# A change to a kernel

A Trainium2 kernel in raw Bass. Each change is traced through the code before it is run; then its result is given, and at the end why.

## The inputs

From the reference program:

~~~python
kernel_name = 'mk_cond_resid_d1_seqx_r2_26c2ff'
_drawn_inputs = setup_inputs
def setup_inputs(seed: int=0):
    np.random.seed(seed)
    _w = jnp.asarray
    def _rec_inputs():
        import jax
        import jax.numpy as jnp
        _rk = jax.random.key(seed)
        x = -0.000125 + 0.9999 * jax.random.normal(jax.random.fold_in(_rk, 1), (32, 512, 512), jnp.float32)
        _lenS = 512 - jax.random.randint(jax.random.fold_in(_rk, 7), (32,), 0, max(1, 512 // 4) + 1, jnp.int32)
        _lenS2 = 512 - jax.random.randint(jax.random.fold_in(_rk, 8), (32,), 0, max(1, 512 // 4) + 1, jnp.int32)
        cond_1024 = -0.00493535 + 1.00056 * jax.random.normal(jax.random.fold_in(_rk, 11), (32, 512), jnp.float32)
        return (x, cond_1024)
    x, cond_1024 = _rec_inputs()
    def _L0_cond_setup():
        import jax, jax.numpy as jnp
        import numpy as np
        import math
        N, T, D, H = (64, 256, 512, 512)
        def lstm_forward(x, h0, Wx, Wh, b):
            Hd = h0.shape[1]
            xW = jnp.einsum('ntd,dg->ntg', x, Wx) + b
            c0 = jnp.zeros_like(h0)
            def step(carry, xw_t):
                prev_h, prev_c = carry
                a = xw_t + prev_h @ Wh
                i = jax.nn.sigmoid(a[:, :Hd])
                f = jax.nn.sigmoid(a[:, Hd:2 * Hd])
                o = jax.nn.sigmoid(a[:, 2 * Hd:3 * Hd])
                g = jnp.tanh(a[:, 3 * Hd:])
                next_c = f * prev_c + i * g
                next_h = o * jnp.tanh(next_c)
                return ((next_h, next_c), next_h)
            (_, _), hs = jax.lax.scan(step, (h0, c0), jnp.swapaxes(xW, 0, 1))
            return jnp.swapaxes(hs, 0, 1)
        key = jax.random.key(seed)
        k1, k2, k3, k4 = jax.random.split(key, 4)
        x = jax.random.normal(k1, (N, T, D), dtype=jnp.float32)
        h0 = jax.random.normal(k2, (N, H), dtype=jnp.float32)
        Wx = jax.random.normal(k3, (D, 4 * H), dtype=jnp.float32) / math.sqrt(D)
        Wh = jax.random.normal(k4, (H, 4 * H), dtype=jnp.float32) / math.sqrt(H)
        b = jnp.zeros((4 * H,), dtype=jnp.float32)
        return {'x': x, 'h0': h0, 'Wx': Wx, 'Wh': Wh, 'b': b}
    _L0_cond_all = _L0_cond_setup()
    _L0_cond_in = {k: v for k, v in _L0_cond_all.items() if k in ('Wx', 'Wh', 'b')}
    del _L0_cond_all
    return {'x': x, 'cond_1024': cond_1024, 'L0_cond_Wx': _L0_cond_in['Wx'], 'L0_cond_Wh': _L0_cond_in['Wh'], 'L0_cond_b': _L0_cond_in['b']}
def setup_inputs(seed=0):
    import zlib
    import numpy as np
    out = dict(_drawn_inputs(seed))
    spreads = {'L0_cond_b': (0.0, 0.1)}
    factors = {}
    for name, (base, spread) in spreads.items():
        noise = np.random.default_rng([zlib.crc32(name.encode()), seed]).standard_normal(out[name].shape)
        drawn = base * np.exp(spread * noise) if base else spread * noise
        out[name] = jnp.asarray(drawn.astype(out[name].dtype))
    for name, factor in factors.items():
        out[name] = (out[name] * factor).astype(out[name].dtype)
    return out
~~~

## The kernel

This version passes the check below.

~~~python
from contextlib import ExitStack
import numpy as np
import concourse.bass as bass
from concourse import mybir
F32 = mybir.dt.float32
F32R = mybir.dt.float32r
F16 = mybir.dt.float16
I32 = mybir.dt.int32
ALU = mybir.AluOpType
ACT = mybir.ActivationFunctionType
AX = mybir.AxisListType
def lstm_residual(nc, x, h0, Wx, Wh, bias, out):
    B, T, D = x.shape
    H = h0.shape[1]
    G = 4 * H
    P = 128
    NJ = H // P
    C = P
    NCH = D // P
    L = 32
    ZW = 4 * C
    TB = P // B
    NB = T // TB
    BODY = 2
    MANT = 23
    EXP_ONE = 127
    TOP = 14
    H_TOP = 12
    LOW_FIELD = EXP_ONE - 30
    ctx = ExitStack()
    with ctx:
        def sb(name, shape, dt=F32):
            return ctx.enter_context(nc.sbuf_tensor(name, shape, dt))
        def bank(name):
            return ctx.enter_context(nc.psum_tensor(name, [P, 512], F32))
        def sem(name):
            return ctx.enter_context(nc.semaphore(name))
        wx_hi = sb("wx_hi", [P, NCH, G], F16)
        wx_lo = sb("wx_lo", [P, NCH, G], F16)
        wh_hi = sb("wh_hi", [P, NCH, G], F16)
        wh_lo = sb("wh_lo", [P, NCH, G], F16)
        wx_raw = sb("wx_raw", [P, NCH, G])
        wh_raw = sb("wh_raw", [P, NCH, G])
        bias_bc = sb("bias_bc", [P, ZW])
        x_in = sb("x_in", [P, 2, TB, C])
        x_T = sb("x_T", [P, NCH, TB, B])
        x_hi = sb("x_hi", [P, 2, NCH, TB * B], F16)
        x_lo = sb("x_lo", [P, 2, NCH, TB * B], F16)
        x_scaled = sb("x_scaled", [P, NCH * TB * B])
        x_res = sb("x_res", [P, 2, TB, C])
        y = sb("y", [P, 2, TB, C])
        h0_in = sb("h0_in", [P, C])
        h0_T = sb("h0_T", [P, NCH, B])
        zx = sb("zx", [P, ZW])
        act = sb("act", [P, ZW])
        fc = sb("fc", [P, C])
        ig = sb("ig", [P, C])
        c = sb("c", [P, C])
        tanh_c = sb("tanh_c", [P, C])
        h32 = sb("h32", [P, 2, C])
        h_hi = sb("h_hi", [P, C], F16)
        h_lo = sb("h_lo", [P, C], F16)
        hT_hi = sb("hT_hi", [P, NCH, B], F16)
        hT_lo = sb("hT_lo", [P, NCH, B], F16)
        wmax4 = sb("wmax4", [P, 2, NCH])
        wmax = sb("wmax", [P, 2])
        wmax_all = sb("wmax_all", [P, 2])
        wfield = sb("wfield", [P, 2], I32)
        wfield_c = sb("wfield_c", [P, 2], I32)
        w_scale = sb("w_scale", [P, 2], I32)
        zs_of_x = sb("zs_of_x", [P, 1])
        zs_of_h = sb("zs_of_h", [P, 1])
        scale_mul = sb("scale_mul", [P, 3], I32)
        scale_add = sb("scale_add", [P, 3], I32)
        xmax = sb("xmax", [P, 1])
        xmax_all = sb("xmax_all", [P, 1])
        xfield = sb("xfield", [P, 1], I32)
        xfield_n = sb("xfield_n", [P, 1], I32)
        zs = sb("zs", [P, 1], I32)
        scales = sb("scales", [P, 2, 3], I32)
        Z = [bank(f"Z{s}") for s in range(TB)]
        wx_loaded = [sem(f"wx_loaded{ch}") for ch in range(NCH)]
        wh_loaded = [sem(f"wh_loaded{ch}") for ch in range(NCH)]
        bias_loaded = sem("bias_loaded")
        h0_loaded = sem("h0_loaded")
        x_loaded = [sem("x_loaded0"), sem("x_loaded1")]
        res_loaded = [sem("res_loaded0"), sem("res_loaded1")]
        y_stored = [sem("y_stored0"), sem("y_stored1")]
        wx_hi_cut = sem("wx_hi_cut")
        wx_lo_cut = sem("wx_lo_cut")
        wh_hi_cut = sem("wh_hi_cut")
        wh_lo_cut = sem("wh_lo_cut")
        wmax4_done = sem("wmax4_done")
        wmax_done = sem("wmax_done")
        wmax_shared = sem("wmax_shared")
        wfield_done = sem("wfield_done")
        wfield_c_done = sem("wfield_c_done")
        w_scale_done = sem("w_scale_done")
        tables_done = sem("tables_done")
        h0_turned = sem("h0_turned")
        c_cleared = sem("c_cleared")
        xmax_done = sem("xmax_done")
        xmax_shared = sem("xmax_shared")
        xfield_done = sem("xfield_done")
        xfield_n_done = sem("xfield_n_done")
        zs_done = sem("zs_done")
        scales_done = sem("scales_done")
        x_turned = sem("x_turned")
        x_scaled_done = sem("x_scaled_done")
        xmax_seen = sem("xmax_seen")
        scales_seen = sem("scales_seen")
        x_hi_cut = sem("x_hi_cut")
        x_lo_cut = sem("x_lo_cut")
        xpart_done = sem("xpart_done")
        z_done = sem("z_done")
        zx_done = sem("zx_done")
        sig_done = sem("sig_done")
        tanh_g_done = sem("tanh_g_done")
        ig_done = sem("ig_done")
        c_done = sem("c_done")
        tanh_c_done = sem("tanh_c_done")
        h_hi_done = sem("h_hi_done")
        hT_hi_done = sem("hT_hi_done")
        h32_done = sem("h32_done")
        h_lo_done = sem("h_lo_done")
        hT_lo_done = sem("hT_lo_done")
        y_done = sem("y_done")
        x_view = x.rearrange("b t (j c) -> j b t c", j=NJ)
        out_view = out.rearrange("b t (j c) -> j b t c", j=NJ)
        wx_view = Wx.rearrange("(j ch l) g -> ch j l g", j=NJ, ch=NCH)
        wh_view = Wh.rearrange("(j ch l) g -> ch j l g", j=NJ, ch=NCH)
        bias_view = bias.rearrange("(g j c) -> j g c", g=4, j=NJ)
        h0_view = h0.rearrange("b (j c) -> j b c", j=NJ)
        HC = C // 2
        def half(tile, a):
            return tile[:, a * HC:(a + 1) * HC]
        def half_gates(tile, a):
            return tile.rearrange("p (g a c) -> p a g c", g=4, a=2)[:, a]
        def by_tile(w):
            return w.rearrange("p (g j c) -> p j g c", g=4, j=NJ)
        def as_tiles(w):
            return w.rearrange("p (j g c) -> p j g c", g=4, j=NJ)
        def x_scale(r):
            return scales[:, r, 0:1].bitcast(F32)
        def h_scale(r):
            return scales[:, r, 1:2].bitcast(F32)
        def z_unscale(r):
            return scales[:, r, 2:3].bitcast(F32)
        def started(value):
            return not isinstance(value, int) or value > 0
        def run_blocks(engine, block):
            def body(i, static):
                for r in range(BODY):
                    n = i * BODY + r
                    block(i, n, r, (lambda k, n=n: n + k < NB) if static else (lambda k: True))
            last = NB // BODY
            body(0, True)
            with engine.Fori(1, last - 2) as i:
                body(i, False)
            body(last - 2, True)
            body(last - 1, True)
        block_ctx = ctx.enter_context(nc.Block())
        @block_ctx.sync
        def _(sp):
            def load_x(n, r):
                for j in range(NJ):
                    sp.dma_start(x_in[L * j:L * j + B, r], x_view[j, :, bass.ds(n * TB, TB), :]).then_inc(x_loaded[r], 16)
            def load_res(n, r):
                for j in range(NJ):
                    sp.dma_start(x_res[L * j:L * j + B, r], x_view[j, :, bass.ds(n * TB, TB), :]).then_inc(res_loaded[r], 16)
            load_x(0, 0)
            load_x(1, 1)
            for ch in range(NCH):
                for j in range(NJ):
                    sp.dma_start(wx_raw[L * j:L * j + L, ch], wx_view[ch, j]).then_inc(wx_loaded[ch], 16)
            for j in range(NJ):
                sp.dma_start(h0_in[L * j:L * j + B], h0_view[j]).then_inc(h0_loaded, 16)
            for ch in range(NCH):
                for j in range(NJ):
                    sp.dma_start(wh_raw[L * j:L * j + L, ch], wh_view[ch, j]).then_inc(wh_loaded[ch], 16)
            for j in range(NJ):
                sp.dma_start(bias_bc[L * j:L * j + B].rearrange("p (g c) -> p g c", g=4),
                             bias_view[j].partition_broadcast(B)).then_inc(bias_loaded, 16)
            load_res(0, 0)
            sp.wait_ge(x_turned, 1)
            load_x(2, 0)
            def block(i, n, r, has):
                if has(3):
                    sp.wait_ge(x_turned, n + 2)
                    load_x(n + 3, 1 - r)
                if has(1):
                    if started(n):
                        sp.wait_ge(y_done, n * TB)
                    load_res(n + 1, 1 - r)
                sp.wait_ge(y_done, n * TB + TB)
                for j in range(NJ):
                    sp.dma_start(out_view[j, :, bass.ds(n * TB, TB), :], y[L * j:L * j + B, r]).then_inc(y_stored[r], 16)
            run_blocks(sp, block)
            for r in range(2):
                sp.wait_ge(y_stored[r], 16 * NJ * (NB // 2))
        @block_ctx.tensor
        def _(pe):
            pe.wait_ge(x_turned, 1)
            for ch in range(NCH):
                pe.wait_ge(wx_loaded[ch], 16 * NJ)
                raw = by_tile(wx_raw[:, ch])
                for j in range(NJ):
                    nc.tensor.matmul(Z[0][L * j:L * j + B, :], x_T[:, ch, 0, :], raw[:, j],
                                     start=(ch == 0), stop=False)
            pe.wait_ge(h0_turned, 1)
            for ch in range(NCH):
                pe.wait_ge(wh_loaded[ch], 16 * NJ)
                raw = by_tile(wh_raw[:, ch])
                for j in range(NJ):
                    mm = nc.tensor.matmul(Z[0][L * j:L * j + B, :], h0_T[:, ch, :], raw[:, j],
                                          start=False, stop=(ch == NCH - 1))
            mm.then_inc(z_done, 1)
            def input_part(t, s, r):
                if isinstance(t, int) and t == 1:
                    pe.wait_ge(wx_hi_cut, NCH)
                    pe.wait_ge(wx_lo_cut, NCH)
                if started(t - TB):
                    pe.wait_ge(zx_done, 2 * (t - TB) + 2)
                for ch in range(NCH):
                    for k, (xp, wp) in enumerate(((x_hi, wx_hi), (x_hi, wx_lo), (x_lo, wx_hi))):
                        for j in range(NJ):
                            mm = nc.tensor.matmul(Z[s][L * j:L * j + B, :], xp[:, r, ch, s * B:(s + 1) * B],
                                                  wp[:, ch, j * ZW:(j + 1) * ZW],
                                                  start=(ch == 0 and k == 0), stop=False)
                mm.then_inc(xpart_done, 1)
            def recurrent_part(t, s):
                for part, ht in enumerate((hT_hi, hT_lo)):
                    for ch in range(NCH):
                        if part == 0 and ch % 2 == 0:
                            pe.wait_ge(hT_hi_done, 2 * t - 1 + ch // 2)
                        if part == 1 and ch == 0:
                            pe.wait_ge(hT_lo_done, t)
                        for w in ((wh_hi, wh_lo) if part == 0 else (wh_hi,)):
                            for j in range(NJ):
                                mm = nc.tensor.matmul(Z[s][L * j:L * j + B, :], ht[:, ch, :], w[:, ch, j * ZW:(j + 1) * ZW],
                                                      start=False, stop=(part == 1 and ch == NCH - 1))
                mm.then_inc(z_done, 1)
            def block(i, n, r, has):
                for s in range(TB):
                    t = n * TB + s
                    if isinstance(t, int) and t == 0:
                        pe.wait_ge(x_hi_cut, 1)
                        pe.wait_ge(x_lo_cut, 1)
                    if isinstance(t, int) and t == 1:
                        pe.wait_ge(wh_hi_cut, NCH)
                        pe.wait_ge(wh_lo_cut, NCH)
                    if started(t):
                        recurrent_part(t, s)
                    if s < TB - 1:
                        input_part(t + 1, s + 1, r)
                    elif has(1):
                        pe.wait_ge(x_hi_cut, n + 2)
                        pe.wait_ge(x_lo_cut, n + 2)
                        input_part(t + 1, 0, 1 - r)
            run_blocks(pe, block)
        @block_ctx.scalar
        def _(sc):
            def cut_x_hi(n, r, busy):
                sc.wait_ge(x_turned, n + 1)
                sc.wait_ge(scales_done, n + 1)
                if busy is not None:
                    sc.wait_ge(xpart_done, busy)
                nc.scalar.activation(x_hi[:, r], x_T[:, :, :, :].rearrange("p ch t b -> p ch (t b)"), ACT.Copy,
                                     scale=x_scale(r)).then_inc(x_hi_cut, 1)
            sc.wait_ge(w_scale_done, 1)
            for ch in range(NCH):
                nc.scalar.activation(as_tiles(wx_hi[:, ch]), by_tile(wx_raw[:, ch]), ACT.Copy,
                                     scale=w_scale[:, 0:1].bitcast(F32)).then_inc(wx_hi_cut, 1)
            sc.wait_ge(w_scale_done, 2)
            for ch in range(NCH):
                nc.scalar.activation(as_tiles(wh_hi[:, ch]), by_tile(wh_raw[:, ch]), ACT.Copy,
                                     scale=w_scale[:, 1:2].bitcast(F32)).then_inc(wh_hi_cut, 1)
                if ch == 0:
                    cut_x_hi(0, 0, None)
            def block(i, n, r, has):
                for s in range(TB):
                    t = n * TB + s
                    for a in range(2):
                        sc.wait_ge(zx_done, 2 * t + 1 + a)
                        nc.scalar.activation(half_gates(act, a)[:, 0:3], half_gates(zx, a)[:, 0:3],
                                             ACT.Sigmoid).then_inc(sig_done, 1)
                        nc.scalar.activation(half_gates(act, a)[:, 3], half_gates(zx, a)[:, 3],
                                             ACT.Tanh).then_inc(tanh_g_done, 1)
                    for a in range(2):
                        sc.wait_ge(c_done, 2 * t + 1 + a)
                        nc.scalar.activation(half(tanh_c, a), half(c, a), ACT.Tanh).then_inc(tanh_c_done, 1)
                    if has(1) and s == 1:
                        cut_x_hi(n + 1, 1 - r, n * TB - 1 if started(n) else None)
            run_blocks(sc, block)
        @block_ctx.vector
        def _(v):
            def turn_x(n, r, count):
                v.wait_ge(x_loaded[r], 16 * NJ * count)
                if started(n):
                    v.wait_ge(x_hi_cut, n)
                    v.wait_ge(x_lo_cut, n)
                nc.vector.transpose(x_T[:, :, :, :].rearrange("p ch t b -> p t ch b"),
                                    x_in[:, r].rearrange("p t (ch l) -> p t ch l", ch=NCH)).then_inc(x_turned, 1)
            def max_of_x(n, r, count):
                v.wait_ge(x_loaded[r], 16 * NJ * count)
                if started(n):
                    v.wait_ge(scales_done, n)
                nc.vector.tensor_reduce(xmax[:, :], x_in[:, r].rearrange("p t c -> p (t c)"), AX.X, ALU.max,
                                        apply_absolute_value=True).then_inc(xmax_done, 1)
            def scale_block(n, r):
                v.wait_ge(xmax_shared, n + 1)
                nc.vector.tensor_scalar(xfield[:, :], xmax_all[:, :].bitcast(I32), 255 << MANT, None,
                                        ALU.bitwise_and).then_inc(xfield_done, 1)
                v.wait_ge(xfield_done, n + 1)
                nc.vector.tensor_scalar(xfield_n[:, :], xfield[:, :], float(LOW_FIELD << MANT), -1.0,
                                        ALU.max, ALU.mult).then_inc(xfield_n_done, 1)
                v.wait_ge(xfield_n_done, n + 1)
                nc.vector.tensor_scalar(zs[:, :], xfield_n[:, :], zs_of_x[:, :], zs_of_h[:, :],
                                        ALU.add, ALU.min).then_inc(zs_done, 1)
                v.wait_ge(zs_done, n + 1)
                nc.vector.scalar_tensor_tensor(scales[:, r], scale_mul[:, :], zs[:, :], scale_add[:, :],
                                               ALU.mult, ALU.add).then_inc(scales_done, 1)
            def weight_scale(k):
                for ch in range(NCH):
                    v.wait_ge((wx_loaded, wh_loaded)[k][ch], 16 * NJ)
                    nc.vector.tensor_reduce(wmax4[:, k, ch:ch + 1], (wx_raw, wh_raw)[k][:, ch], AX.X, ALU.max,
                                            apply_absolute_value=True).then_inc(wmax4_done, 1)
                v.wait_ge(wmax4_done, NCH * (k + 1))
                nc.vector.tensor_reduce(wmax[:, k:k + 1], wmax4[:, k], AX.X, ALU.max).then_inc(wmax_done, 1)
                v.wait_ge(wmax_shared, k + 1)
                nc.vector.tensor_scalar(wfield[:, k:k + 1], wmax_all[:, k:k + 1].bitcast(I32), 255 << MANT, None,
                                        ALU.bitwise_and).then_inc(wfield_done, 1)
                v.wait_ge(wfield_done, k + 1)
                nc.vector.tensor_scalar(wfield_c[:, k:k + 1], wfield[:, k:k + 1], float(LOW_FIELD << MANT), None,
                                        ALU.max).then_inc(wfield_c_done, 1)
                v.wait_ge(wfield_c_done, k + 1)
                nc.vector.tensor_scalar(w_scale[:, k:k + 1], wfield_c[:, k:k + 1], -1.0,
                                        float((2 * EXP_ONE + TOP) << MANT), ALU.mult, ALU.add).then_inc(w_scale_done, 1)
            def cut_w_lo(k, ch):
                lo, hi, raw = (wx_lo, wh_lo)[k], (wx_hi, wh_hi)[k], (wx_raw, wh_raw)[k]
                v.wait_ge((wx_hi_cut, wh_hi_cut)[k], ch + 1)
                for j in range(NJ):
                    cut = nc.vector.scalar_tensor_tensor(as_tiles(lo[:, ch])[:, j], by_tile(raw[:, ch])[:, j],
                                                         w_scale[:, k:k + 1].bitcast(F32), as_tiles(hi[:, ch])[:, j],
                                                         ALU.mult, ALU.subtract)
                cut.then_inc((wx_lo_cut, wh_lo_cut)[k], 1)
            def scale_tables():
                v.wait_ge(w_scale_done, 2)
                nc.vector.tensor_scalar(zs_of_x[:, :], w_scale[:, 0:1], float((EXP_ONE + TOP) << MANT), None,
                                        ALU.add).then_inc(tables_done, 1)
                nc.vector.tensor_scalar(zs_of_h[:, :], w_scale[:, 1:2], float(H_TOP << MANT), None,
                                        ALU.add).then_inc(tables_done, 1)
                nc.vector.memset(scale_mul[:, 0:2], 1).then_inc(tables_done, 1)
                nc.vector.memset(scale_mul[:, 2:3], -1).then_inc(tables_done, 1)
                nc.vector.tensor_scalar(scale_add[:, 0:2], w_scale[:, :], -1.0, float(EXP_ONE << MANT),
                                        ALU.mult, ALU.add).then_inc(tables_done, 1)
                nc.vector.memset(scale_add[:, 2:3], (2 * EXP_ONE) << MANT).then_inc(tables_done, 1)
                v.wait_ge(tables_done, 6)
            def prepare():
                nc.vector.memset(c[:, :], 0.0).then_inc(c_cleared, 1)
                max_of_x(0, 0, 1)
                turn_x(0, 0, 1)
                weight_scale(0)
                v.wait_ge(h0_loaded, 16 * NJ)
                nc.vector.transpose(h0_T[:, :, :], h0_in[:, :].rearrange("p (ch l) -> p ch l", ch=NCH)).then_inc(h0_turned, 1)
                for ch in range(NCH):
                    cut_w_lo(0, ch)
                weight_scale(1)
                scale_tables()
                scale_block(0, 0)
                max_of_x(1, 1, 1)
                for ch in range(NCH):
                    cut_w_lo(1, ch)
            def high_part_of_h(t, a, q):
                v.wait_ge(tanh_c_done, 2 * t + 1 + a)
                nc.vector.scalar_tensor_tensor(half(h_hi, a), half_gates(act, a)[:, 2], h_scale(q), half(tanh_c, a),
                                               ALU.mult, ALU.mult).then_inc(h_hi_done, 1)
            def turn_high_part(t, a):
                v.wait_ge(h_hi_done, 2 * t + 1 + a)
                nc.vector.transpose(hT_hi[:, NCH // 2 * a:NCH // 2 * (a + 1), :],
                                    half(h_hi, a).rearrange("p (ch l) -> p ch l", l=L)).then_inc(hT_hi_done, 1)
            def step(t, s, r):
                first = isinstance(t, int) and t == 0
                q = r if s < TB - 1 else 1 - r
                v.wait_ge(z_done, t + 1)
                scale = 1.0 if first else z_unscale(r)
                for a in range(2):
                    nc.vector.scalar_tensor_tensor(half_gates(zx, a), half_gates(Z[s], a), scale,
                                                   half_gates(bias_bc, a), ALU.mult, ALU.add).then_inc(zx_done, 1)
                v.wait_ge(sig_done, 2 * t + 1)
                nc.vector.tensor_tensor(half(fc, 0), half_gates(act, 0)[:, 1], half(c, 0), ALU.mult)
                v.wait_ge(tanh_g_done, 2 * t + 1)
                nc.vector.tensor_tensor(half(ig, 0), half_gates(act, 0)[:, 0], half_gates(act, 0)[:, 3], ALU.mult).then_inc(ig_done, 1)
                v.wait_ge(ig_done, 2 * t + 1)
                nc.vector.tensor_tensor(half(c, 0), half(fc, 0), half(ig, 0), ALU.add).then_inc(c_done, 1)
                v.wait_ge(sig_done, 2 * t + 2)
                nc.vector.tensor_tensor(half(fc, 1), half_gates(act, 1)[:, 1], half(c, 1), ALU.mult)
                v.wait_ge(tanh_g_done, 2 * t + 2)
                nc.vector.tensor_tensor(half(ig, 1), half_gates(act, 1)[:, 0], half_gates(act, 1)[:, 3], ALU.mult).then_inc(ig_done, 1)
                high_part_of_h(t, 0, q)
                v.wait_ge(ig_done, 2 * t + 2)
                nc.vector.tensor_tensor(half(c, 1), half(fc, 1), half(ig, 1), ALU.add).then_inc(c_done, 1)
                turn_high_part(t, 0)
                high_part_of_h(t, 1, q)
                turn_high_part(t, 1)
                if started(t - 1):
                    v.wait_ge(y_done, t - 1)
                nc.vector.tensor_tensor(h32[:, s % 2], act[:, 2 * C:3 * C], tanh_c[:, :], ALU.mult).then_inc(h32_done, 1)
                v.wait_ge(h32_done, t + 1)
                nc.vector.scalar_tensor_tensor(h_lo[:, :], h32[:, s % 2], h_scale(q), h_hi[:, :],
                                               ALU.mult, ALU.subtract).then_inc(h_lo_done, 1)
                v.wait_ge(h_lo_done, t + 1)
                nc.vector.transpose(hT_lo[:, :, :], h_lo[:, :].rearrange("p (ch l) -> p ch l", ch=NCH)).then_inc(hT_lo_done, 1)
            def block(i, n, r, has):
                for s in range(TB):
                    step(n * TB + s, s, r)
                    if has(1) and s == 0:
                        scale_block(n + 1, 1 - r)
                    if has(1) and s == 1:
                        turn_x(n + 1, 1 - r, i + 1 + r)
                    if has(2) and s == 2:
                        max_of_x(n + 2, r, i + 2)
            prepare()
            v.wait_ge(c_cleared, 1)
            v.wait_ge(bias_loaded, 16 * NJ)
            run_blocks(v, block)
        @block_ctx.gpsimd
        def _(pool):
            def share_xmax(n):
                pool.wait_ge(xmax_done, n + 1)
                pool.sem_inc(xmax_seen, 1)
                nc.gpsimd.partition_all_reduce(xmax_all[:, :], xmax[:, :], P, bass.bass_isa.ReduceOp.max).then_inc(xmax_shared, 1)
            def cut_x_lo(n, r):
                pool.wait_ge(x_turned, n + 1)
                pool.wait_ge(scales_done, n + 1)
                pool.sem_inc(scales_seen, 1)
                nc.gpsimd.tensor_scalar(x_scaled[:, :], x_T[:, :, :, :].rearrange("p ch t b -> p (ch t b)"),
                                        x_scale(r), None, ALU.mult).then_inc(x_scaled_done, 1)
                pool.wait_ge(x_scaled_done, n + 1)
                pool.wait_ge(x_hi_cut, n + 1)
                nc.gpsimd.tensor_tensor(x_lo[:, r], x_scaled[:, :].rearrange("p (ch tb) -> p ch tb", ch=NCH),
                                        x_hi[:, r], ALU.subtract).then_inc(x_lo_cut, 1)
            for k in range(2):
                pool.wait_ge(wmax_done, k + 1)
                nc.gpsimd.partition_all_reduce(wmax_all[:, k:k + 1], wmax[:, k:k + 1], P,
                                               bass.bass_isa.ReduceOp.max).then_inc(wmax_shared, 1)
            share_xmax(0)
            cut_x_lo(0, 0)
            share_xmax(1)
            def block(i, n, r, has):
                for s in range(TB):
                    t = n * TB + s
                    pool.wait_ge(h32_done, t + 1)
                    if s == 0:
                        pool.wait_ge(res_loaded[r], (i + 1) * (16 * NJ))
                        if started(i):
                            pool.wait_ge(y_stored[r], i * (16 * NJ))
                    nc.gpsimd.tensor_tensor(y[:, r, s], h32[:, s % 2], x_res[:, r, s], ALU.add).then_inc(y_done, 1)
                    if has(1) and s == 1:
                        cut_x_lo(n + 1, 1 - r)
                    if has(2) and s == 2:
                        share_xmax(n + 2)
            run_blocks(pool, block)
def kernel(x, cond_1024, L0_cond_Wx, L0_cond_Wh, L0_cond_b):
    import concourse.bacc as bacc
    from concourse.bass_utils import run_bass_kernel_spmd
    nc = bacc.Bacc("TRN2", target_bir_lowering=False, num_devices=1)
    given = {"x": x, "h0": cond_1024, "Wx": L0_cond_Wx, "Wh": L0_cond_Wh, "bias": L0_cond_b}
    arrays = {f"in_{name}": np.ascontiguousarray(a) for name, a in given.items()}
    ins = [nc.dram_tensor(name, a.shape, mybir.dt.from_np(a.dtype), kind="ExternalInput").ap()
           for name, a in arrays.items()]
    y = nc.dram_tensor("out_y", arrays["in_x"].shape, F32, kind="ExternalOutput").ap()
    lstm_residual(nc, *ins, y)
    return run_bass_kernel_spmd(nc, [arrays], core_ids=[0]).results[0]["out_y"]
~~~

## The check

Each version is built for the chip and then run in the instruction-level simulator with its race detector on. The run must end, and the outputs must be finite and agree with the reference within bounds. A version can fail by a data race, a semaphore race, a deadlock, NaN or inf, wrong values, a read of memory that it has not written, or a refusal by the build. The simulator fills memory that was never written with NaN and refuses most reads of bytes that still belong to an earlier tile.

## Change 1, to the kernel above

~~~diff
--- before.py
+++ after.py
@@ -51,7 +51,6 @@
         y = sb("y", [P, 2, TB, C])
         h0_in = sb("h0_in", [P, C])
         h0_T = sb("h0_T", [P, NCH, B])
-        zx = sb("zx", [P, ZW])
         act = sb("act", [P, ZW])
         fc = sb("fc", [P, C])
         ig = sb("ig", [P, C])
@@ -70,14 +69,14 @@
         w_scale = sb("w_scale", [P, 2], I32)
         zs_of_x = sb("zs_of_x", [P, 1])
         zs_of_h = sb("zs_of_h", [P, 1])
-        scale_mul = sb("scale_mul", [P, 3], I32)
-        scale_add = sb("scale_add", [P, 3], I32)
+        scale_mul = sb("scale_mul", [P, 4], I32)
+        scale_add = sb("scale_add", [P, 4], I32)
         xmax = sb("xmax", [P, 1])
         xmax_all = sb("xmax_all", [P, 1])
         xfield = sb("xfield", [P, 1], I32)
         xfield_n = sb("xfield_n", [P, 1], I32)
         zs = sb("zs", [P, 1], I32)
-        scales = sb("scales", [P, 2, 3], I32)
+        scales = sb("scales", [P, 2, 4], I32)
         Z = [bank(f"Z{s}") for s in range(TB)]
         wx_loaded = [sem(f"wx_loaded{ch}") for ch in range(NCH)]
         wh_loaded = [sem(f"wh_loaded{ch}") for ch in range(NCH)]
@@ -113,7 +112,8 @@
         x_lo_cut = sem("x_lo_cut")
         xpart_done = sem("xpart_done")
         z_done = sem("z_done")
-        zx_done = sem("zx_done")
+        banks_opened = sem("banks_opened")
+        bias_placed = sem("bias_placed")
         sig_done = sem("sig_done")
         tanh_g_done = sem("tanh_g_done")
         ig_done = sem("ig_done")
@@ -144,8 +144,10 @@
             return scales[:, r, 0:1].bitcast(F32)
         def h_scale(r):
             return scales[:, r, 1:2].bitcast(F32)
+        def z_scale(r):
+            return scales[:, r, 2:3].bitcast(F32)
         def z_unscale(r):
-            return scales[:, r, 2:3].bitcast(F32)
+            return scales[:, r, 3:4].bitcast(F32)
         def started(value):
             return not isinstance(value, int) or value > 0
         def run_blocks(engine, block):
@@ -169,6 +171,9 @@
                 for j in range(NJ):
                     sp.dma_start(x_res[L * j:L * j + B, r], x_view[j, :, bass.ds(n * TB, TB), :]).then_inc(res_loaded[r], 16)
             load_x(0, 0)
+            for j in range(NJ):
+                sp.dma_start(bias_bc[L * j:L * j + B].rearrange("p (g c) -> p g c", g=4),
+                             bias_view[j].partition_broadcast(B)).then_inc(bias_loaded, 16)
             load_x(1, 1)
             for ch in range(NCH):
                 for j in range(NJ):
@@ -178,9 +183,6 @@
             for ch in range(NCH):
                 for j in range(NJ):
                     sp.dma_start(wh_raw[L * j:L * j + L, ch], wh_view[ch, j]).then_inc(wh_loaded[ch], 16)
-            for j in range(NJ):
-                sp.dma_start(bias_bc[L * j:L * j + B].rearrange("p (g c) -> p g c", g=4),
-                             bias_view[j].partition_broadcast(B)).then_inc(bias_loaded, 16)
             load_res(0, 0)
             sp.wait_ge(x_turned, 1)
             load_x(2, 0)
@@ -200,33 +202,36 @@
                 sp.wait_ge(y_stored[r], 16 * NJ * (NB // 2))
         @block_ctx.tensor
         def _(pe):
+            def add(bank, j, lhsT, rhs, last=False):
+                return nc.tensor.matmul(bank[L * j:L * j + B, :], lhsT, rhs, start=False, stop=last, skip_group_check=True)
             pe.wait_ge(x_turned, 1)
+            for s in range(TB):
+                for j in range(NJ):
+                    mm = nc.tensor.matmul(Z[s][L * j:L * j + B, :], x_T[:, 0, 0, :],
+                                          x_in[:, 0].rearrange("p t c -> p (t c)"), start=True, stop=True)
+                mm.then_inc(banks_opened, 1)
+            pe.wait_ge(bias_placed, 1)
             for ch in range(NCH):
                 pe.wait_ge(wx_loaded[ch], 16 * NJ)
                 raw = by_tile(wx_raw[:, ch])
                 for j in range(NJ):
-                    nc.tensor.matmul(Z[0][L * j:L * j + B, :], x_T[:, ch, 0, :], raw[:, j],
-                                     start=(ch == 0), stop=False)
+                    add(Z[0], j, x_T[:, ch, 0, :], raw[:, j])
             pe.wait_ge(h0_turned, 1)
             for ch in range(NCH):
                 pe.wait_ge(wh_loaded[ch], 16 * NJ)
                 raw = by_tile(wh_raw[:, ch])
                 for j in range(NJ):
-                    mm = nc.tensor.matmul(Z[0][L * j:L * j + B, :], h0_T[:, ch, :], raw[:, j],
-                                          start=False, stop=(ch == NCH - 1))
+                    mm = add(Z[0], j, h0_T[:, ch, :], raw[:, j], ch == NCH - 1)
             mm.then_inc(z_done, 1)
             def input_part(t, s, r):
                 if isinstance(t, int) and t == 1:
                     pe.wait_ge(wx_hi_cut, NCH)
                     pe.wait_ge(wx_lo_cut, NCH)
-                if started(t - TB):
-                    pe.wait_ge(zx_done, 2 * (t - TB) + 2)
+                pe.wait_ge(bias_placed, t + 1)
                 for ch in range(NCH):
-                    for k, (xp, wp) in enumerate(((x_hi, wx_hi), (x_hi, wx_lo), (x_lo, wx_hi))):
+                    for xp, wp in ((x_hi, wx_hi), (x_hi, wx_lo), (x_lo, wx_hi)):
                         for j in range(NJ):
-                            mm = nc.tensor.matmul(Z[s][L * j:L * j + B, :], xp[:, r, ch, s * B:(s + 1) * B],
-                                                  wp[:, ch, j * ZW:(j + 1) * ZW],
-                                                  start=(ch == 0 and k == 0), stop=False)
+                            mm = add(Z[s], j, xp[:, r, ch, s * B:(s + 1) * B], wp[:, ch, j * ZW:(j + 1) * ZW])
                 mm.then_inc(xpart_done, 1)
             def recurrent_part(t, s):
                 for part, ht in enumerate((hT_hi, hT_lo)):
@@ -237,8 +242,7 @@
                             pe.wait_ge(hT_lo_done, t)
                         for w in ((wh_hi, wh_lo) if part == 0 else (wh_hi,)):
                             for j in range(NJ):
-                                mm = nc.tensor.matmul(Z[s][L * j:L * j + B, :], ht[:, ch, :], w[:, ch, j * ZW:(j + 1) * ZW],
-                                                      start=False, stop=(part == 1 and ch == NCH - 1))
+                                mm = add(Z[s], j, ht[:, ch, :], w[:, ch, j * ZW:(j + 1) * ZW], part == 1 and ch == NCH - 1)
                 mm.then_inc(z_done, 1)
             def block(i, n, r, has):
                 for s in range(TB):
@@ -267,6 +271,13 @@
                     sc.wait_ge(xpart_done, busy)
                 nc.scalar.activation(x_hi[:, r], x_T[:, :, :, :].rearrange("p ch t b -> p ch (t b)"), ACT.Copy,
                                      scale=x_scale(r)).then_inc(x_hi_cut, 1)
+            def place_bias(t, s, scale):
+                if started(t - TB):
+                    sc.wait_ge(tanh_g_done, 2 * (t - TB) + 2)
+                nc.scalar.activation(Z[s][:, :], bias_bc[:, :], ACT.Copy, scale=scale).then_inc(bias_placed, 1)
+            sc.wait_ge(bias_loaded, 16 * NJ)
+            sc.wait_ge(banks_opened, TB)
+            place_bias(0, 0, 1.0)
             sc.wait_ge(w_scale_done, 1)
             for ch in range(NCH):
                 nc.scalar.activation(as_tiles(wx_hi[:, ch]), by_tile(wx_raw[:, ch]), ACT.Copy,
@@ -277,18 +288,26 @@
                                      scale=w_scale[:, 1:2].bitcast(F32)).then_inc(wh_hi_cut, 1)
                 if ch == 0:
                     cut_x_hi(0, 0, None)
+                    place_bias(1, 1, z_scale(0))
             def block(i, n, r, has):
                 for s in range(TB):
                     t = n * TB + s
+                    scale = 1.0 if isinstance(t, int) and t == 0 else z_unscale(r)
+                    sc.wait_ge(z_done, t + 1)
                     for a in range(2):
-                        sc.wait_ge(zx_done, 2 * t + 1 + a)
-                        nc.scalar.activation(half_gates(act, a)[:, 0:3], half_gates(zx, a)[:, 0:3],
-                                             ACT.Sigmoid).then_inc(sig_done, 1)
-                        nc.scalar.activation(half_gates(act, a)[:, 3], half_gates(zx, a)[:, 3],
-                                             ACT.Tanh).then_inc(tanh_g_done, 1)
+                        nc.scalar.activation(half_gates(act, a)[:, 0:3], half_gates(Z[s], a)[:, 0:3],
+                                             ACT.Sigmoid, scale=scale).then_inc(sig_done, 1)
+                        nc.scalar.activation(half_gates(act, a)[:, 3], half_gates(Z[s], a)[:, 3],
+                                             ACT.Tanh, scale=scale).then_inc(tanh_g_done, 1)
                     for a in range(2):
                         sc.wait_ge(c_done, 2 * t + 1 + a)
                         nc.scalar.activation(half(tanh_c, a), half(c, a), ACT.Tanh).then_inc(tanh_c_done, 1)
+                    if s < TB - 2:
+                        place_bias(t + 2, s + 2, z_scale(r))
+                    elif has(1):
+                        if s == TB - 2:
+                            sc.wait_ge(scales_done, n + 2)
+                        place_bias(t + 2, s + 2 - TB, z_scale(1 - r))
                     if has(1) and s == 1:
                         cut_x_hi(n + 1, 1 - r, n * TB - 1 if started(n) else None)
             run_blocks(sc, block)
@@ -350,12 +369,13 @@
                                         ALU.add).then_inc(tables_done, 1)
                 nc.vector.tensor_scalar(zs_of_h[:, :], w_scale[:, 1:2], float(H_TOP << MANT), None,
                                         ALU.add).then_inc(tables_done, 1)
-                nc.vector.memset(scale_mul[:, 0:2], 1).then_inc(tables_done, 1)
-                nc.vector.memset(scale_mul[:, 2:3], -1).then_inc(tables_done, 1)
+                nc.vector.memset(scale_mul[:, 0:3], 1).then_inc(tables_done, 1)
+                nc.vector.memset(scale_mul[:, 3:4], -1).then_inc(tables_done, 1)
                 nc.vector.tensor_scalar(scale_add[:, 0:2], w_scale[:, :], -1.0, float(EXP_ONE << MANT),
                                         ALU.mult, ALU.add).then_inc(tables_done, 1)
-                nc.vector.memset(scale_add[:, 2:3], (2 * EXP_ONE) << MANT).then_inc(tables_done, 1)
-                v.wait_ge(tables_done, 6)
+                nc.vector.memset(scale_add[:, 2:3], 0).then_inc(tables_done, 1)
+                nc.vector.memset(scale_add[:, 3:4], (2 * EXP_ONE) << MANT).then_inc(tables_done, 1)
+                v.wait_ge(tables_done, 7)
             def prepare():
                 nc.vector.memset(c[:, :], 0.0).then_inc(c_cleared, 1)
                 max_of_x(0, 0, 1)
@@ -380,13 +400,7 @@
                 nc.vector.transpose(hT_hi[:, NCH // 2 * a:NCH // 2 * (a + 1), :],
                                     half(h_hi, a).rearrange("p (ch l) -> p ch l", l=L)).then_inc(hT_hi_done, 1)
             def step(t, s, r):
-                first = isinstance(t, int) and t == 0
                 q = r if s < TB - 1 else 1 - r
-                v.wait_ge(z_done, t + 1)
-                scale = 1.0 if first else z_unscale(r)
-                for a in range(2):
-                    nc.vector.scalar_tensor_tensor(half_gates(zx, a), half_gates(Z[s], a), scale,
-                                                   half_gates(bias_bc, a), ALU.mult, ALU.add).then_inc(zx_done, 1)
                 v.wait_ge(sig_done, 2 * t + 1)
                 nc.vector.tensor_tensor(half(fc, 0), half_gates(act, 0)[:, 1], half(c, 0), ALU.mult)
                 v.wait_ge(tanh_g_done, 2 * t + 1)
@@ -422,7 +436,6 @@
                         max_of_x(n + 2, r, i + 2)
             prepare()
             v.wait_ge(c_cleared, 1)
-            v.wait_ge(bias_loaded, 16 * NJ)
             run_blocks(v, block)
         @block_ctx.gpsimd
         def _(pool):
~~~

### Trace

1. Hunks in order.
   - `zx` [P,512] fp32 goes.
   - `scale_mul`, `scale_add` and `scales` grow from 3 to 4 columns.
   - `zx_done` goes; `banks_opened` and `bias_placed` come.
   - `z_scale` reads column 2; `z_unscale` moves to column 3.
   - The SP queue issues the bias DMAs right after `load_x(0, 0)`.
   - PE gets the helper `add` (start=False) and 16 opening matmuls over Z[0..3] that read `x_T[:, 0, 0, :]` and `x_in[:, 0]`. The wait on `zx_done` becomes one on `bias_placed`.
   - ScalarE gets `place_bias`, which writes Z, and its gate activations read Z with a scale.
   - The vector tables are rebuilt with 7 increments. The vector z step, its `z_done` wait and its `bias_loaded` wait go.

2. Sizes. x is (32,512,512), so B=32, T=512, C=128, NCH=NJ=4, ZW=512, TB=4, NB=128. Z is four banks of 512 fp32. SBUF shrinks by 2048 bytes per partition and grows by 16 bytes, so space is no issue.

3. Scale tables. `scale_mul` is [1,1,1,-1]. `scale_add` columns 0:2 come from `w_scale`, column 2 is 0 and column 3 is 254<<23. There are seven increments: zs_of_x, zs_of_h, two mul memsets, the add op and two add memsets. `v.wait_ge(tables_done, 7)` matches. Column 2 is zs and column 3 is 254<<23 minus zs, the exponent field of the reciprocal. All are multiples of 2^23 with small factors, so fp32 holds them exactly. All four columns are written before `scales_done`.

4. Do the written-bits let matmuls add onto a bias placed by ScalarE? For each s and j the opening matmul has start=True, output 32 partitions by 512 columns. The Trainium skill's PSUM page says the first matmul clears the bits over its bank and quadrant and then sets them on its output columns, and that ScalarE writes leave the bits alone. Four j values cover four quadrants, so all bits of all four banks are set. No later matmul has start=True: `add` fixes `start=False`. Each later sum adds onto whatever `place_bias` wrote, and that write covers the full [128,512]. The output is 4-byte, which is legal for ScalarE.

5. Are the opening operands written? PE waits `x_turned >= 1`. Before that increment the vector queue waited `x_loaded[0] >= 64`, so both x_T and x_in[:, 0] are complete. rhs is [128,512] fp32 and lhsT [128,32] fp32, which are legal SBUF operands and fit one bank. Values are finite, and they are overwritten by the bias.

6. Who next overwrites those operands? For x_T it is `turn_x(1, 1, 1)`, after vector step 1. That step needs `sig_done` at 3, so `z_done` at 2, so PE is well past the opening group. Ordered.

7. For x_in[:, 0] the next writer is on the SP queue: `sp.wait_ge(x_turned, 1)` and then `load_x(2, 0)`, four DMAs into `x_in[L * j:L * j + B, 0]`. Does any semaphore from PE reach SP before it? SP's waits up to that point are this one alone. PE's group is released by the same value, `pe.wait_ge(x_turned, 1)`, and its only increment is `mm.then_inc(banks_opened, 1)`, awaited only by ScalarE. Before the change x_in was read by vector alone: `max_of_x(0, 0, 1)` stands before `turn_x(0, 0, 1)` on the in-order vector queue, so x_turned covered both readers. The new third reader is covered by neither.

8. Could queue position supply the order? SP issues the weight, h0, bias and residual loads earlier, but the DMA page states that issue order does not order completion, and those DMAs wait on nothing from PE. The sixteen fp32 matmuls begin at the same event that releases the load. A late DMA would be timing only. So the PE read of x_in[:, 0] and the DMA write of block 2 are unordered on all 128 partitions. The bytes' values do not matter to the result, yet the accesses conflict for a race detector.

9. Remaining places: bank reuse. `place_bias(t+2)` writes bank (t+2)%4. At t=2 it goes into Z[0] after waiting `tanh_g_done >= 2`, which covers both halves of step 0's reads. At t=0 it goes into Z[2], ordered by `banks_opened >= 4`. PE's `input_part(t)` waits `bias_placed >= t+1`; counts are t=0 to 1 and t=1 to 2, and step t places number t+3. At t=511 and 510 `has(1)` is false, and t=509 placed number 512. Counts agree.

10. Do engines collide on a bank? ScalarE reads Z[t%4] after `z_done >= t+1`; PE is then on (t+1)%4, and its next write of Z[t%4] needs `bias_placed >= t+5`, issued after step t's reads. Vector no longer touches Z.

11. Removed waits. The act WAR once passed through `zx_done`. Now ScalarE step t+1 waits `z_done >= t+2`, which needs `hT_lo_done >= t+1`, later than h32 of step t. The vector reads of act and tanh_c are covered. The bias wait moved to ScalarE, 16*NJ matching the four DMAs.

12. Deadlock and scale reuse. At s=2 ScalarE waits `scales_done >= n+2`, produced by vector after step s=0 from an already shared maximum. At startup, Z[0]'s bias needs only the opening group and bias DMAs. `scale_block(n+1)` overwrites slot 1-r after step 4n. Block n-1's gate reads are covered by sig_done, and its bias placements by the PE chain behind z_done. No cycle appears.

13. Weighing. The bias-in-PSUM scheme, counts and table arithmetic hold. The one open access is the opening matmuls' moving operand `x_in[:, 0]` against `load_x(2, 0)`, with only x_turned=1 before both. It is missing on every schedule and occurs near the start, so a data race is the forecast.

Verdict before the run: it fails with a data race (chance of passing: 7 in 100).

### Result

The version failed with a data race.

~~~text
RaceCondition: Single-core race (core 0)
WRITE(x_in) without proper synchronization with prior op READ(x_in) which is PE instruction #16, but this WRITE is only synchronized with PE instructions through #0. The current op is SDMA packets on HWDGE queue of SP (qSPDynamicHW) engines 0,1,2,3,4,5,6,7,8,9,10,11,12,13,14,15 (#52 on engine 0).
Prior Instruction I-339 :  PE Matmult out=[dt.float32@Z3_set+49152:[[512, 32], [1, 512]]] in=[dt.float32@x_in_set:[[1024, 128], [1, 512]], dt.float32@x_T_set:[[512, 128], [1, 32]]] start_tensor_calc=True stop_tensor_calc=True tile_size=(128, 32) tile_position=(0, 96)  update:S[banks_opened]++1
Current Instruction I-105 :  SP DMACopy wait:S[x_turned]>=1 out=[dt.float32@x_in_set:[[1024, 32], [128, 4], [1, 128]]] in=[dt.float32@in_x_set+4096:[[262144, 32], [512, 4], [1, 128]]] queue=qSPDynamicHW mode=Copy oob_is_err=True cce_op=AluOpType.bypass single_packet=False ant_dge_precooked=True  update:S[x_loaded0]+=16
~~~

## Trying a fix

Step 7 found this fault. I-339, the opening matmul into Z3, reads `x_in[:, 0]`; I-105, from `load_x(2, 0)`, overwrites it after only `x_turned` >= 1. SP must also await all four `banks_opened` increments; later `load_x` calls follow it in order.

~~~diff
--- before.py
+++ after.py
@@ -186,4 +186,5 @@
             load_res(0, 0)
             sp.wait_ge(x_turned, 1)
+            sp.wait_ge(banks_opened, TB)
             load_x(2, 0)
             def block(i, n, r, has):
~~~

The fourth `banks_opened` increment sits on the last of the 16 opening matmuls, so the load follows every PE read of `x_in`. PE needs only `x_turned` for that group, so no cycle arises, and `banks_opened` never rises past TB. The kept `x_turned` wait still orders the load after the vector reads. The remaining risk is a hidden fault in the bias written to PSUM; the recounted bank, scale and activation orders appear sound. Chance of passing: 89 in 100.

The patched version passed the check.

The run confirms that the added wait cures the race; the patched version was not run on a chip. The overlap of `load_x(2, 0)` with the opening matmuls, and the earlier start of everything SP issues behind it, is given up; the rest of the change stays. "SP must also await" is too strong: an opening moving operand that is already written, and whose next write already comes after the opening matmuls, would also do. No second place needs mending.

## Why change 1 failed

A rewrite must be ordered after each reader's completion; a wait on a value that only releases the reader gives no such order. The rule comes from the message and the code. Before the change `x_turned` sufficed, as both readers stood on the vector queue.

The overlap is possible on a chip, but by the code it would not change the output: `place_bias` overwrites all of each Z before any sum.

The trace in hindsight. The forecast was right, and by the real cause. Step 7 decided it, with step 8 ruling out queue position.

Step 9 is false in "after waiting `tanh_g_done >= 2`". That call is `place_bias(4, 0, ...)` with an integer t, so `started(t - TB)` is `started(0)`, which is False, and no wait is issued. The order comes from ScalarE's earlier `sc.wait_ge(c_done, 2 * t + 1 + a)` at t=0, a=1: vector issues that increment after waiting `tanh_g_done` at 2.

The other counts recompute: 7 table increments, 16 bytes of growth, and `bias_placed` reaching 512 at t=509. The pass of the patched version settles, in the simulator only, the doubts on written-bits, bank reuse, scale reuse and deadlock. No second fault was named.

To carry over. When a change lets another engine read a buffer that a DMA or a further engine refills, check that the refill's waits cover that reader's completion. A wait that merely releases the reader does not, even where the value read is thrown away.
